# A change to a kernel

A Trainium2 kernel in Tile for eight cores. Each change is traced through the code before it is run; then its result is given, and at the end why.

## The inputs

From the reference program:

~~~python
kernel_name = 'mk_conv_preact_d1_conv_nhwc256_868303'
_drawn_inputs = setup_float32
def setup_float32(seed: int = 0):
    np.random.seed(seed)
    _w = jnp.asarray
    def _rec_inputs():
        import jax
        import jax.numpy as jnp
        _gk = jax.random.key(0)
        x = 7.22e-05 + 1 * jax.random.normal(jax.random.fold_in(_gk, 1), (32, 32, 32, 256), jnp.float32)
        return x
    x = _rec_inputs()
    def _L0_conv_setup():
        import jax, jax.numpy as jnp
        import numpy as np
        C = 256
        key = jax.random.key(0)
        ks = jax.random.split(key, 9)
        B, H, W = (32, 32, 32)
        s = C ** (-0.5)
        inputs = jax.random.normal(ks[0], (B, H, W, C), jnp.float32)
        Wq = jax.random.normal(ks[1], (C, C), jnp.float32) * s
        Wk = jax.random.normal(ks[2], (C, C), jnp.float32) * s
        Wv = jax.random.normal(ks[3], (C, C), jnp.float32) * s
        Wo = jax.random.normal(ks[4], (C, C), jnp.float32) * s
        bq = jnp.zeros((C,), jnp.float32)
        bk = jnp.zeros((C,), jnp.float32)
        bv = jnp.zeros((C,), jnp.float32)
        bo = jnp.zeros((C,), jnp.float32)
        return {'inputs': inputs, 'Wq': Wq, 'bq': bq, 'Wk': Wk, 'bk': bk, 'Wv': Wv, 'bv': bv, 'Wo': Wo, 'bo': bo}
    _L0_conv_all = _L0_conv_setup()
    _L0_conv_in = {k: v for k, v in _L0_conv_all.items() if k in ('Wq', 'bq', 'Wk', 'bk', 'Wv', 'bv', 'Wo', 'bo', )}
    del _L0_conv_all
    return {
        "x": x,
        "L0_conv_Wq": _L0_conv_in["Wq"],
        "L0_conv_bq": _L0_conv_in["bq"],
        "L0_conv_Wk": _L0_conv_in["Wk"],
        "L0_conv_bk": _L0_conv_in["bk"],
        "L0_conv_Wv": _L0_conv_in["Wv"],
        "L0_conv_bv": _L0_conv_in["bv"],
        "L0_conv_Wo": _L0_conv_in["Wo"],
        "L0_conv_bo": _L0_conv_in["bo"],
    }
def setup_float32(seed=0):
    import zlib
    import numpy as np
    out = dict(_drawn_inputs(seed))
    spreads = {'L0_conv_bq': (0.0, 0.8),
     'L0_conv_bk': (0.0, 0.8),
     'L0_conv_bv': (0.0, 0.1),
     'L0_conv_bo': (0.0, 0.1)}
    factors = {}
    for name, (base, spread) in spreads.items():
        noise = np.random.default_rng([zlib.crc32(name.encode()), seed]).standard_normal(out[name].shape)
        drawn = base * np.exp(spread * noise) if base else spread * noise
        out[name] = jnp.asarray(drawn.astype(out[name].dtype))
    for name, factor in factors.items():
        out[name] = (out[name] * factor).astype(out[name].dtype)
    return out
def setup_inputs():
    return {k: jnp.asarray(v).astype(jnp.bfloat16) for k, v in setup_float32(0).items()}
~~~

## The kernel

This version passes the check below.

~~~python
from contextlib import ExitStack
import concourse.bass as bass
import concourse.tile as tile
from concourse import mybir
from concourse.kernels.custom_comms import collective
from concourse.libnrt import (
    PhysicalAddress,
    get_dma_mask_from_physical,
    logical_to_physical_core_id,
)
F32 = mybir.dt.float32
BF16 = mybir.dt.bfloat16
ALU = mybir.AluOpType
ACT = mybir.ActivationFunctionType
ET = mybir.EngineType
N_CORES = 8
B = 4
C = 256
T = 1024
VW = 264
QT = 256
NQ = B * T // 128
DEN_LO, DEN_HI = 1e-25, 1e25
PIECES = [(0, 0, 8), (1, 0, 4), (1, 4, 4), (2, 0, 4), (2, 4, 2), (2, 6, 1), (2, 7, 1)] + [
    (3, j, 1) for j in range(8)]
SOLO = len(PIECES) - 2
UNITS = [(b, q, QT) for b in range(B) for q in range(0, T, QT)][:-1] + [
    (B - 1, T - QT, QT // 2), (B - 1, T - QT // 2, QT // 2)]
def input_shard_spec():
    return {"x": (("core_a", "core_b", "hbm"), None, None, None)}
def _phys(arm, rank):
    base = arm.logical - arm.logical % 8
    return logical_to_physical_core_id(base + rank, arm.node_id_4 & 1, trn_type="TRN2")
def kernel(tc, ins, outs):
    nc = tc.nc
    x, out = ins["x"], outs[0]
    x_rows = x[:, :, :, :].rearrange("b h w c -> b (h w) c")
    x_d = x_rows.rearrange("b (j p) c -> b p j c", p=128)
    out_d = out[:, :, :, :].rearrange("b h w c -> b (h w) c").rearrange(
        "(r b) (j p) c -> b p r j c", b=B, p=128)
    with ExitStack() as es:
        const = es.enter_context(tc.sbuf_pool(name="const", bufs=1))
        big = es.enter_context(tc.sbuf_pool(name="big", bufs=1))
        work = es.enter_context(tc.sbuf_pool(name="work", bufs=2))
        ppool = es.enter_context(tc.sbuf_pool(name="ppool", bufs=3))
        small = es.enter_context(tc.sbuf_pool(name="small", bufs=4))
        ps_s = es.enter_context(tc.psum_pool(name="ps_s", bufs=4))
        ps_o = es.enter_context(tc.psum_pool(name="ps_o", bufs=2))
        ps_p = es.enter_context(tc.psum_pool(name="ps_p", bufs=2))
        xn_all = big.tile([128, B, 8, C], BF16, name="xn_all")
        xT_all = big.tile([128, B, 2, T], BF16, name="xT_all")
        xn = [xn_all[:, b, :, :] for b in range(B)]
        xT = [xT_all[:, b, :, :] for b in range(B)]
        wq = const.tile([128, 2, C], BF16, name="wq")
        wk = const.tile([128, 2, C], BF16, name="wk")
        wv = const.tile([128, 2, C], BF16, name="wv")
        wo = const.tile([128, 2, C], BF16, name="wo")
        bqc = const.tile([128, 2], BF16, name="bqc")
        bvc = const.tile([128, 2], BF16, name="bvc")
        bor = const.tile([1, C], BF16, name="bor")
        for i in range(4):
            nc.sync.dma_start(out=xn[0][:, 2 * i:2 * i + 2, :], in_=x_d[0][:, 2 * i:2 * i + 2, :])
        for t, nm in ((wq, "L0_conv_Wq"), (wk, "L0_conv_Wk"), (wv, "L0_conv_Wv"), (wo, "L0_conv_Wo")):
            nc.sync.dma_start(out=t[:], in_=ins[nm][:, :].rearrange("(k p) c -> p k c", p=128))
        with nc.allow_non_contiguous_dma(reason="256 bias values, one per partition"):
            nc.sync.dma_start(out=bqc[:], in_=ins["L0_conv_bq"][:].rearrange("(e p) -> p e", p=128))
            nc.sync.dma_start(out=bvc[:], in_=ins["L0_conv_bv"][:].rearrange("(e p) -> p e", p=128))
        nc.sync.dma_start(out=bor[:], in_=ins["L0_conv_bo"][None, :])
        for b in range(1, B):
            nc.sync.dma_start_transpose(out=xT[b], in_=x_rows[b])
        for b in range(1, B):
            nc.sync.dma_start(out=xn[b], in_=x_d[b])
        es.enter_context(tc.manual_schedule(engines={ET.PE, ET.DVE, ET.Activation, ET.Pool}))
        warm = const.tile([128, 128], BF16, name="warm")
        nc.vector.memset(warm[:], 0.0)
        ident = const.tile([128, 128], BF16, name="ident")
        nc.gpsimd.memset(ident[:], 1.0)
        nc.gpsimd.affine_select(out=ident[:], in_=ident[:], pattern=[[-1, 128]], base=0,
                                channel_multiplier=1, compare_op=ALU.is_equal, fill=0.0)
        gmat = const.tile([128, 16, 8], F32, name="gmat")
        nc.gpsimd.memset(gmat[:], 1.0 / 8.0)
        nc.gpsimd.affine_select(out=gmat[:], in_=gmat[:], pattern=[[-8, 16], [0, 8]], base=0,
                                channel_multiplier=1, compare_op=ALU.is_ge, fill=0.0)
        nc.gpsimd.affine_select(out=gmat[:], in_=gmat[:], pattern=[[8, 16], [0, 8]], base=7,
                                channel_multiplier=-1, compare_op=ALU.is_ge, fill=0.0)
        gmat0 = const.tile([128, 16, 8], F32, name="gmat0")
        nc.gpsimd.tensor_scalar(gmat0[:], gmat[:], 1.0 / T, None, ALU.mult)
        ones = const.tile([128, 128], BF16, name="ones")
        nc.vector.memset(ones[:], 1.0)
        mhalf = const.tile([128, 2], F32, name="mhalf")
        nc.vector.memset(mhalf[:], -0.5)
        vt = [big.tile([128, 8, VW], BF16, name=f"vt{i}") for i in range(2)]
        for v in vt:
            nc.vector.memset(v[:, :, C:C + 1], 1.0)
        mm = const.tile([128, 2, C], BF16, name="mm")
        wp = const.tile([128, 2, C], BF16, name="wp")
        mm0 = const.tile([128, 2, C], BF16, name="mm0")
        wp0 = const.tile([128, 2, C], BF16, name="wp0")
        rstd0 = const.tile([128, 2], F32, name="rstd0")
        ucol = const.tile([128, 2], F32, name="ucol")
        bb = const.tile([128, C], F32, name="bb")
        bvs = const.tile([128, 2, 128], BF16, name="bvs")
        wT = {}
        def evac(eng, out, in_):
            (nc.scalar.copy if eng is nc.scalar else eng.tensor_copy)(out=out, in_=in_)
        def w_transpose(nm, w, eng, pool=(ps_o, "o")):
            t = const.tile([128, 2, C], BF16, name=f"w{nm}T")
            pt = pool[0].tile([128, 2, C], BF16, name="pt", tag=pool[1])
            for e in range(2):
                for k in range(2):
                    nc.tensor.transpose(pt[:, e, k * 128:(k + 1) * 128],
                                        w[:, k, e * 128:(e + 1) * 128], ident[:])
            evac(eng, t[:], pt[:])
            wT[nm] = t
        def w_product(dst, lt, rt, engs, pool=(ps_o, "o")):
            for c in range(2):
                pm = pool[0].tile([128, C], F32, name="pm", tag=pool[1])
                for e in range(2):
                    nc.tensor.matmul(pm[:], lhsT=lt[:, e, c * 128:(c + 1) * 128],
                                     rhs=rt[:, e, :], start=(e == 0), stop=(e == 1))
                evac(engs[c], dst[:, c, :], pm[:])
        def u_col():
            pu = ps_p.tile([128, 2], F32, name="pu", tag="p")
            for c in range(2):
                for e in range(2):
                    nc.tensor.matmul(pu[:, c:c + 1], lhsT=wT["k"][:, e, c * 128:(c + 1) * 128],
                                     rhs=bqc[:, e:e + 1], start=(e == 0), stop=(e == 1))
            evac(nc.scalar, ucol[:], pu[:])
        def b_row():
            pbb = ps_o.tile([128, C], F32, name="pbb", tag="o")
            for e in range(2):
                nc.tensor.matmul(pbb[:], lhsT=bvs[:, e, :], rhs=wo[:, e, :], start=(e == 0), stop=False)
            nc.tensor.matmul(pbb[:], lhsT=ones[0:1, :], rhs=bor[:], start=False, stop=True)
            nc.vector.tensor_copy(out=bb[:], in_=pbb[:])
        def group(pg, mv, mat, rstd):
            nc.tensor.matmul(pg.rearrange("p a b -> p (a b)"), lhsT=mat[:].rearrange("p a b -> p (a b)"),
                             rhs=mv[:].rearrange("p a b -> p (a b)"), start=True, stop=True)
            g = small.tile([128, 2], F32, name="g")
            nc.vector.tensor_copy(out=g[:], in_=pg[:, :, 0])
            var = small.tile([128, 2], F32, name="var")
            ng = small.tile([128, 2], F32, name="ng")
            nc.vector.tensor_scalar(ng[:], pg[:, :, 0], -1.0, None, ALU.mult)
            for k in range(2):
                nc.vector.scalar_tensor_tensor(var[:, k:k + 1], g[:, k:k + 1], ng[:, k:k + 1], pg[:, k, 1:2],
                                               ALU.mult, ALU.add)
            nc.vector.tensor_scalar(var[:], var[:], 1e-5, 1e-5, ALU.add, ALU.max)
            nc.gpsimd.tensor_tensor(rstd[:], var[:], mhalf[:], ALU.pow)
            return g, ng
        def normalise(b, g, rstd, cols, k):
            nc.vector.tensor_scalar(xT[b][:, k, cols], xT[b][:, k, cols], g[:, k:k + 1], rstd[:, k:k + 1],
                                    ALU.subtract, ALU.mult)
        halves = [slice(0, 512), slice(512, 1024)]
        stats = {}
        def norm_stats(b, k):
            if k == 0:
                stats[b] = small.tile([128, 2, 2, 6], F32, name="st"), small.tile([128, 2, 2], F32, name="mv")
            st, mv = stats[b]
            for h in range(2):
                nc.vector.bn_stats(out=st[:, k, h, :], in_=xT[b][:, k, halves[h]])
            nc.vector.bn_aggr(out=mv[:, k, :], in_=st[:, k, :, :].rearrange("p a b -> p (a b)"))
            if k:
                sq = small.tile([128, 2], F32, name="sq")
                nc.vector.tensor_tensor(sq[:], mv[:, :, 0], mv[:, :, 0], ALU.mult)
                nc.vector.tensor_tensor(mv[:, :, 1], mv[:, :, 1], sq[:], ALU.add)
        def norm_apply(b):
            pg = ps_p.tile([128, 2, 2], F32, name="pg", tag="p")
            rstd = small.tile([128, 2], F32, name="rstd")
            g, _ = group(pg[:], stats[b][1], gmat, rstd)
            for k in range(2):
                normalise(b, g, rstd, slice(0, T), k)
        tT = {}
        def proj_t(b, c, cols, on_dve=False, pool=(ps_p, "p")):
            t = tT[b]
            n = cols.stop - cols.start
            p = pool[0].tile([128, 512], F32, name="pt2", tag=pool[1])
            for k in range(2):
                nc.tensor.matmul(p[:, 0:n], lhsT=(mm if b else mm0)[:, k, c * 128:(c + 1) * 128],
                                 rhs=xT[b][:, k, cols], start=(k == 0), stop=(k == 1))
            if b:
                nc.scalar.activation(out=t[:, c, cols], in_=p[:, 0:n], func=ACT.Identity, bias=ucol[:, c:c + 1])
            elif on_dve:
                nc.vector.tensor_scalar(t[:, c, cols], p[:, 0:n], ucol[:, c:c + 1], rstd0[:, c:c + 1],
                                        ALU.add, ALU.mult)
            else:
                nc.scalar.activation(out=t[:, c, cols], in_=p[:, 0:n], func=ACT.Identity, bias=ur[:, c:c + 1],
                                     scale=rstd0[:, c:c + 1])
        def proj_v(b, jj):
            v = vt[b % 2]
            p = ps_p.tile([128, 2, C], F32, name="pv", tag="p")
            for i in range(2):
                j = 2 * jj + i
                for k in range(2):
                    nc.tensor.matmul(p[:, i, :], lhsT=xT[b][:, k, j * 128:(j + 1) * 128],
                                     rhs=(wp if b else wp0)[:, k, :], start=(k == 0), stop=(k == 1))
            nc.vector.tensor_tensor(v[:, 2 * jj:2 * jj + 2, 0:C], p[:],
                                    bb[:].unsqueeze(1).broadcast_to([128, 2, C]), ALU.add)
        pT = {}
        def scores(u, part):
            b, q, w = UNITS[u]
            ms = 512 // w
            if part == 0:
                pT[u] = ppool.tile([128, 8, w], BF16, name="pT", tag="pT")
            p = ps_s.tile([128, ms, w], F32, name="ps", tag="ps")
            for i in range(ms):
                m = ms * part + i
                for k in range(2):
                    nc.tensor.matmul(p[:, i, :], lhsT=xT[b][:, k, m * 128:(m + 1) * 128],
                                     rhs=tT[b][:, k, q:q + w], start=(k == 0), stop=(k == 1))
            nc.scalar.activation(out=pT[u][:, ms * part:ms * (part + 1), :], in_=p[:], func=ACT.Exp, scale=1.0 / 16.0)
        recv = [big.tile([128, N_CORES, nj, C], BF16, name=f"recv{i}") for i, (_, _, nj) in enumerate(PIECES)]
        y = [r[:, 0, :, :] for r in recv]
        y_at = {8 * b + j + d: (i, d) for i, (b, j, nj) in enumerate(PIECES) for d in range(nj)}
        rinv = const.tile([128, NQ], F32, name="rinv")
        def attend(u, i):
            b, q, _ = UNITS[u]
            p = ps_o.tile([128, C + 1], F32, name="po", tag="o")
            for m in range(8):
                nc.tensor.matmul(p[:], lhsT=pT[u][:, m, i * 128:(i + 1) * 128],
                                 rhs=vt[b % 2][:, m, 0:C + 1], start=(m == 0), stop=(m == 7))
            j = q // 128 + i
            n = 8 * b + j
            piece, d = y_at[n]
            r = rinv[:, n:n + 1]
            nc.vector.reciprocal(out=r, in_=p[:, C:C + 1])
            nc.vector.scalar_tensor_tensor(y[piece][:, d, :], p[:, 0:C], r, xn[b][:, j, :],
                                           ALU.mult, ALU.add)
            return piece if d == PIECES[piece][2] - 1 else None
        flag = const.tile([128, 1], BF16, name="flag")
        flags = const.tile([128, N_CORES, 1], BF16, name="flags")
        unsafe = const.tile([1, 1], mybir.dt.int32, name="unsafe")
        def check_send():
            kept = const.tile([128, NQ], F32, name="kept")
            same = const.tile([128, NQ], F32, name="same")
            nc.vector.tensor_scalar(kept[:], rinv[:], 1.0 / DEN_HI, 1.0 / DEN_LO, ALU.max, ALU.min)
            with nc.allow_low_precision("counts up to 32"):
                nc.vector.scalar_tensor_tensor(same[:], kept[:], 1.0, rinv[:], ALU.mult, ALU.is_equal,
                                               accum_out=flag[:])
            cc = state["cc"]
            cc.remote_dma_broadcast_einops(flags[:], flag[:], remote_sem=cc.sems[-1], repeat="R p f -> S p R f")
        def check_recv():
            cc = state["cc"]
            cc.wait_inc(cc.sems[-1], 16, acquire=[flags[:]])
            pf = ps_o.tile([1, N_CORES], F32, name="pf", tag="o")
            nc.tensor.matmul(pf[:], lhsT=ones[:, 0:1], rhs=flags[:, :, 0], start=True, stop=True)
            count = small.tile([1, 1], F32, name="count")
            nc.vector.reduce_sum(out=count[:], in_=pf[:], axis=mybir.AxisListType.X)
            nc.vector.tensor_scalar(unsafe[:], count[:], float(N_CORES * 128 * NQ), None, ALU.not_equal)
            return nc.values_load(unsafe[0:1, 0:1])
        y_all = nc.dram_tensor("y_all", [B * T, C], BF16)
        g_all = nc.dram_tensor("g_all", [N_CORES * B * T, C], BF16)
        def exact():
            v = vt[0]
            for k in range(2):
                nc.vector.tensor_scalar(xT[0][:, k, :], xT[0][:, k, :], rstd0[:, k:k + 1], None, ALU.mult)
            with tc.For_i(0, B) as b:
                with tc.For_i(0, 8) as n:
                    p = ps_p.tile([128, C], F32, name="pv", tag="p")
                    for k in range(2):
                        nc.tensor.matmul(p[:], lhsT=xT_all[:, bass.ds(b, 1), k, bass.ds(n * 128, 128)].rearrange("p a c -> p (a c)"), rhs=wp[:, k, :],
                                         start=(k == 0), stop=(k == 1))
                    nc.vector.tensor_tensor(v[:, bass.ds(n, 1), 0:C].rearrange("p a c -> p (a c)"), p[:], bb[:],
                                            ALU.add)
                with tc.For_i(0, 8) as n:
                    tt = small.tile([128, 2, 128], BF16, name="tt", bufs=1)
                    p = ps_p.tile([128, 2, 128], F32, name="pt2", tag="p")
                    for c in range(2):
                        for k in range(2):
                            nc.tensor.matmul(p[:, c, :], lhsT=mm[:, k, c * 128:(c + 1) * 128],
                                             rhs=xT_all[:, bass.ds(b, 1), k, bass.ds(n * 128, 128)].rearrange("p a c -> p (a c)"), start=(k == 0), stop=(k == 1))
                        nc.vector.tensor_scalar(tt[:, c, :], p[:, c, :], ucol[:, c:c + 1], None, ALU.add)
                    p = [ps_s.tile([128, 512], F32, name="ps", tag="ps") for _ in range(2)]
                    top = small.tile([128, 2], F32, name="top")
                    for h in range(2):
                        for k in range(2):
                            nc.tensor.matmul(p[h][:], lhsT=tt[:, k, :],
                                             rhs=xT_all[:, bass.ds(b, 1), k, h * 512:(h + 1) * 512].rearrange("p a c -> p (a c)"),
                                             start=(k == 0), stop=(k == 1))
                        nc.vector.reduce_max(out=top[:, h:h + 1], in_=p[h][:], axis=mybir.AxisListType.X)
                    low = small.tile([128, 1], F32, name="low")
                    nc.vector.tensor_scalar(low[:], top[:, 0:1], top[:, 1:2], -1.0 / 16.0, ALU.max, ALU.mult)
                    pp = ppool.tile([128, 8, QT], BF16, name="pT")
                    for h in range(2):
                        nc.scalar.activation(out=pp[:, 2 * h:2 * h + 2, :],
                                             in_=p[h][:].rearrange("p (a c) -> p a c", c=QT),
                                             func=ACT.Exp, bias=low[:], scale=1.0 / 16.0)
                    row = pp[:].rearrange("p a b -> p (a b)")
                    pt = ps_p.tile([128, T], BF16, name="px", tag="p")
                    for m in range(8):
                        nc.tensor.transpose(pt[:, m * 128:(m + 1) * 128], row[:, m * 128:(m + 1) * 128], ident[:])
                    nc.vector.tensor_copy(out=row[:, T:2 * T], in_=pt[:])
                    po = ps_o.tile([128, C + 1], F32, name="po", tag="o")
                    for m in range(8):
                        nc.tensor.matmul(po[:], lhsT=row[:, T + m * 128:T + (m + 1) * 128],
                                         rhs=v[:, m, 0:C + 1], start=(m == 0), stop=(m == 7))
                    r = small.tile([128, 1], F32, name="r")
                    nc.vector.reciprocal(out=r[:], in_=po[:, C:C + 1])
                    yy = small.tile([128, C], BF16, name="yy", bufs=1)
                    nc.vector.scalar_tensor_tensor(yy[:], po[:, 0:C], r[:], xn_all[:, bass.ds(b, 1), bass.ds(n, 1), :].rearrange("p b a c -> p (b a c)"), ALU.mult, ALU.add)
                    nc.gpsimd.dma_start(out=y_all[bass.ds(n * 128 + b * T, 128), :], in_=yy[:])
            collective(tc, "AllGather", ALU.bypass, groups, [y_all[:, :]], [g_all[:, :]])
            nc.gpsimd.dma_start(out=out[:, :, :, :].rearrange("b h w c -> (b h w) c"), in_=g_all[:, :])
        groups = [list(range(N_CORES))]
        near, far = range(1, 4), range(4, 8)
        state = {"stack": ExitStack()}
        def ship(i):
            if i == 0:
                state["cc"] = state["stack"].enter_context(tc.collective(
                    replica_groups=groups, shared_outs=[r[:, 1:, :, :] for r in recv] + [flags[:]],
                    sems=2 * len(PIECES) - SOLO + 2))
            cc = state["cc"]
            b, j, nj = PIECES[i]
            sem = {r: cc.sems[i if i < SOLO else 2 * i - SOLO + (r in far)] for r in range(1, 8)}
            for arm in tc.SwitchCoreId([ET.Pool, ET.SP] + [ET.Activation] * (i >= SOLO), n=256):
                rank = arm.logical % 8
                if rank:
                    dst = _phys(arm, 0)
                    pa = PhysicalAddress.from_phys(dst, node_id=arm.node_id_4)
                    cc.remote_dma(recv[i][:, rank, :, :].rearrange("p a b -> p (a b)"),
                                  y[i].rearrange("p a b -> p (a b)"),
                                  remote_sem=sem[rank], local_sem=cc.sems[-2], pid=pa.pnc, routing_id=pa.rid,
                                  dma_engine_mask=get_dma_mask_from_physical(arm.pa.phys, dst))
                else:
                    if i == 0:
                        cc.wait_entry_barrier(synchronizes=[recv[0][:, 1:, :, :]])
                    if i >= SOLO:
                        nc.scalar.dma_start(out=out_d[b][:, 0, j:j + nj, :], in_=y[i])
                    for ranks in (range(1, 8),) if i < SOLO else (near, far):
                        total = sum(bin(get_dma_mask_from_physical(_phys(arm, r), arm.pa.phys)).count("1")
                                    for r in ranks)
                        cc.wait_inc(sem[ranks[0]], total, acquire=[recv[i][:, ranks[0]:ranks[-1] + 1, :, :]])
                        if i < SOLO:
                            ranks = range(N_CORES)
                        if nj > 2:
                            for r in ranks:
                                nc.sync.dma_start(out=out_d[b][:, r, j:j + nj, :], in_=recv[i][:, r, :, :])
                        else:
                            for d in range(nj):
                                nc.sync.dma_start(out=out_d[b][:, ranks[0]:ranks[-1] + 1, j + d, :],
                                                  in_=recv[i][:, ranks[0]:ranks[-1] + 1, d, :])
        def sent():
            cc = state["cc"]
            for arm in tc.SwitchCoreId([ET.Pool], n=256):
                if arm.logical % 8:
                    mask = get_dma_mask_from_physical(arm.pa.phys, _phys(arm, 0))
                    cc.wait_inc(cc.sems[-2], bin(mask).count("1") * len(PIECES),
                                acquire_for_writing=y, block_collective=True)
        pw = ps_o.tile([128, 128], F32, name="pw", tag="o")
        for i in range(18):
            nc.tensor.matmul(pw[:], lhsT=warm[:], rhs=warm[:], start=True, stop=True)
        gr = [ps_p.tile([128, 512], F32, name="gr", tag="p") for _ in range(2)]
        for j in range(8):
            for k in range(2):
                xk = xn[0][:, j, k * 128:(k + 1) * 128]
                nc.tensor.matmul(gr[k][:, 0:128], lhsT=xk, rhs=xk, start=(j == 0), stop=False)
                nc.tensor.matmul(gr[k][:, 128:129], lhsT=xk, rhs=ones[:, 0:1], start=False, stop=(j == 7))
        mv0 = small.tile([128, 2, 2], F32, name="mv0")
        junk = small.tile([128, 128], F32, name="junk", bufs=1)
        for k in range(2):
            nc.vector.scalar_tensor_tensor(junk[:], gr[k][:, 0:128], 1.0, ident[:], ALU.mult, ALU.mult,
                                           accum_out=mv0[:, k, 1:2])
            nc.vector.tensor_copy(out=mv0[:, k, 0:1], in_=gr[k][:, 128:129])
        px = {}
        def x_transpose(h, k, pool):
            px[h, k] = pool[0].tile([128, 512], BF16, name="px", tag=pool[1])
            for j in range(4):
                nc.tensor.transpose(px[h, k][:, j * 128:(j + 1) * 128],
                                    xn[0][:, 4 * h + j, k * 128:(k + 1) * 128], ident[:])
        def centre(h, k):
            if k:
                nc.vector.tensor_scalar(xT[0][:, k, halves[h]], px[h, k][:], g[:, k:k + 1], None, ALU.subtract)
            else:
                nc.scalar.activation(out=xT[0][:, k, halves[h]], in_=px[h, k][:], func=ACT.Identity,
                                     bias=ng[:, k:k + 1])
        def x_scale(dst, src, k, eng):
            if eng is nc.scalar:
                nc.scalar.activation(out=dst[:, k, :], in_=src[:, k, :], func=ACT.Identity, scale=rstd0[:, k:k + 1])
            else:
                eng.tensor_scalar(dst[:, k, :], src[:, k, :], rstd0[:, k:k + 1], None, ALU.mult)
        s_pool, o_pool, p_pool = (ps_s, "ps"), (ps_o, "o"), (ps_p, "p")
        w_transpose("q", wq, nc.scalar)
        w_transpose("k", wk, nc.scalar)
        x_transpose(0, 1, s_pool)
        nc.gpsimd.tensor_copy(out=bvs[:], in_=bvc[:].unsqueeze(2).broadcast_to([128, 2, 128]))
        g, ng = group(gr[0][:, 256:260].rearrange("p (a b) -> p a b", a=2), mv0, gmat0, rstd0)
        w_transpose("v", wv, nc.scalar)
        x_transpose(0, 0, s_pool)
        centre(0, 1)
        w_product(mm, wT["q"], wT["k"], (nc.scalar, nc.vector), s_pool)
        centre(0, 0)
        u_col()
        x_transpose(1, 1, o_pool)
        x_transpose(1, 0, o_pool)
        w_product(wp, wT["v"], wo, (nc.vector, nc.vector), p_pool)
        x_scale(mm0, mm, 0, nc.scalar)
        x_scale(mm0, mm, 1, nc.vector)
        ur = small.tile([128, 2], F32, name="ur")
        nc.vector.tensor_tensor(ur[:], ucol[:], rstd0[:], ALU.mult)
        centre(1, 1)
        centre(1, 0)
        for k in range(2):
            x_scale(wp0, wp, k, nc.gpsimd)
        tT[0] = work.tile([128, 2, T], BF16, name="tT")
        quarters = [slice(0, 256), slice(256, 512)]
        for cols, pool in zip(quarters + halves[1:], (s_pool, s_pool, p_pool)):
            for c in range(2):
                proj_t(0, c, cols, c == 1, pool)
            if cols is quarters[1]:
                b_row()
        for i in range(4):
            scores(0, i)
            proj_v(0, i)
        def attend_ship(u, i):
            piece = attend(u, i)
            if piece is not None:
                ship(piece)
        last = B * T // QT - 2
        for u in range(last):
            b, q = divmod(u, B)
            nxt = b + 1 < B
            for i in range(2):
                scores(u + 1, 2 * i)
                if nxt and q == 1 and i == 1:
                    norm_apply(b + 1)
                if u + 1 == last and i == 1:
                    break
                scores(u + 1, 2 * i + 1)
                if nxt and q >= 2:
                    if q == 2 and i == 0:
                        tT[b + 1] = work.tile([128, 2, T], BF16, name="tT")
                    for e in range(2):
                        if q == 2:
                            proj_t(b + 1, e, halves[i])
                        else:
                            proj_v(b + 1, 2 * i + e)
                attend_ship(u, i)
                if nxt and q == 0:
                    norm_stats(b + 1, i)
        pieces = []
        for s, a in (((last, 3), (last - 1, 1)), (None, (last, 0)), ((last + 1, 0), (last, 1)),
                     ((last + 1, 1), None), ((last + 2, 0), None), ((last + 2, 1), None),
                     (None, (last + 1, 0)), (None, (last + 2, 0))):
            if a is not None:
                pieces.append(attend(*a))
            if s is not None:
                scores(*s)
            if s is None or s[0] < last + 1 or s == (last + 2, 1):
                for piece in pieces:
                    ship(piece)
                pieces = []
        check_send()
        sent()
        bad = check_recv()
        state["stack"].close()
        with tc.If(bad != 0, preferred_fallthrough_block=False):
            exact()
~~~

## The check

Each version is built for the chip and then run in the instruction-level simulator with its race detector on. The run must end, and the outputs must be finite and agree with the reference within bounds. A version can fail by a data race, a semaphore race, a deadlock, NaN or inf, wrong values, a read of memory that it has not written, or a refusal by the build. The simulator fills memory that was never written with NaN and refuses most reads of bytes that still belong to an earlier tile. Tile gives a tile its slot at its first write; tiles of one tag take their slots in the order in which the code first writes them, while other ready work may be reordered; a deadlock over slots is found when the kernel is built. The race detector takes semaphore waits and drains, with what follows from them, as order. Queue order serves between TensorE's matmuls and transposes, except in the row-tile case below; on another engine it does not order a compute instruction's write after an earlier compute instruction's read, whatever the distance. It also counts as data races, when nothing orders them, two engines on one PSUM bank and 32-partition quadrant, reads included; two matmuls from different row tiles of one tiling mode into one bank and quadrant; and two Pool instructions in which different Q7 cores both read or both write the same 16 partitions, the cores being counted from each operand's start partition. A wait on an engine's compute instruction covers its earlier compute instructions. Most reads of SBUF or PSUM bytes last written under another tensor's name are refused, padding included.

## Change 1, to the kernel above

~~~diff
--- before.py
+++ after.py
@@ -57,7 +57,7 @@
         wo = const.tile([128, 2, C], BF16, name="wo")
         bqc = const.tile([128, 2], BF16, name="bqc")
         bvc = const.tile([128, 2], BF16, name="bvc")
-        bor = const.tile([1, C], BF16, name="bor")
+        bor = const.tile([128, C], BF16, name="bor")
         for i in range(4):
             nc.sync.dma_start(out=xn[0][:, 2 * i:2 * i + 2, :], in_=x_d[0][:, 2 * i:2 * i + 2, :])
         for t, nm in ((wq, "L0_conv_Wq"), (wk, "L0_conv_Wk"), (wv, "L0_conv_Wv"), (wo, "L0_conv_Wo")):
@@ -65,7 +65,7 @@
         with nc.allow_non_contiguous_dma(reason="256 bias values, one per partition"):
             nc.sync.dma_start(out=bqc[:], in_=ins["L0_conv_bq"][:].rearrange("(e p) -> p e", p=128))
             nc.sync.dma_start(out=bvc[:], in_=ins["L0_conv_bv"][:].rearrange("(e p) -> p e", p=128))
-        nc.sync.dma_start(out=bor[:], in_=ins["L0_conv_bo"][None, :])
+        nc.sync.dma_start(out=bor[:], in_=ins["L0_conv_bo"][None, :].broadcast_to([128, C]))
         for b in range(1, B):
             nc.sync.dma_start_transpose(out=xT[b], in_=x_rows[b])
         for b in range(1, B):
@@ -112,13 +112,15 @@
                                         w[:, k, e * 128:(e + 1) * 128], ident[:])
             evac(eng, t[:], pt[:])
             wT[nm] = t
-        def w_product(dst, lt, rt, engs, pool=(ps_o, "o")):
+        def w_product(lt, rt, pool=(ps_o, "o")):
+            out = []
             for c in range(2):
                 pm = pool[0].tile([128, C], F32, name="pm", tag=pool[1])
                 for e in range(2):
                     nc.tensor.matmul(pm[:], lhsT=lt[:, e, c * 128:(c + 1) * 128],
                                      rhs=rt[:, e, :], start=(e == 0), stop=(e == 1))
-                evac(engs[c], dst[:, c, :], pm[:])
+                out.append(pm)
+            return out
         def u_col():
             pu = ps_p.tile([128, 2], F32, name="pu", tag="p")
             for c in range(2):
@@ -129,9 +131,8 @@
         def b_row():
             pbb = ps_o.tile([128, C], F32, name="pbb", tag="o")
             for e in range(2):
-                nc.tensor.matmul(pbb[:], lhsT=bvs[:, e, :], rhs=wo[:, e, :], start=(e == 0), stop=False)
-            nc.tensor.matmul(pbb[:], lhsT=ones[0:1, :], rhs=bor[:], start=False, stop=True)
-            nc.vector.tensor_copy(out=bb[:], in_=pbb[:])
+                nc.tensor.matmul(pbb[:], lhsT=bvs[:, e, :], rhs=wo[:, e, :], start=(e == 0), stop=(e == 1))
+            nc.vector.tensor_tensor(bb[:], pbb[:], bor[:], ALU.add)
         def group(pg, mv, mat, rstd):
             nc.tensor.matmul(pg.rearrange("p a b -> p (a b)"), lhsT=mat[:].rearrange("p a b -> p (a b)"),
                              rhs=mv[:].rearrange("p a b -> p (a b)"), start=True, stop=True)
@@ -347,18 +348,29 @@
         pw = ps_o.tile([128, 128], F32, name="pw", tag="o")
         for i in range(18):
             nc.tensor.matmul(pw[:], lhsT=warm[:], rhs=warm[:], start=True, stop=True)
-        gr = [ps_p.tile([128, 512], F32, name="gr", tag="p") for _ in range(2)]
-        for j in range(8):
-            for k in range(2):
-                xk = xn[0][:, j, k * 128:(k + 1) * 128]
-                nc.tensor.matmul(gr[k][:, 0:128], lhsT=xk, rhs=xk, start=(j == 0), stop=False)
-                nc.tensor.matmul(gr[k][:, 128:129], lhsT=xk, rhs=ones[:, 0:1], start=False, stop=(j == 7))
+        gr = ps_p.tile([128, 512], F32, name="gr", tag="p")
+        sm = ps_p.tile([128, 512], F32, name="sm", tag="p")
         mv0 = small.tile([128, 2, 2], F32, name="mv0")
-        junk = small.tile([128, 128], F32, name="junk", bufs=1)
-        for k in range(2):
-            nc.vector.scalar_tensor_tensor(junk[:], gr[k][:, 0:128], 1.0, ident[:], ALU.mult, ALU.mult,
-                                           accum_out=mv0[:, k, 1:2])
-            nc.vector.tensor_copy(out=mv0[:, k, 0:1], in_=gr[k][:, 128:129])
+        xsq, junk = vt[1][:, :, 0:128], vt[1][:, 0, 128:256]
+        def total(col, lhsT, first=False, final=False):
+            nc.tensor.matmul(sm[:, col:col + 1], lhsT=lhsT, rhs=ones[:, 0:1], start=first, stop=final)
+        def squares(i):
+            for j in (2 * i, 2 * i + 1):
+                total(1, xsq[:, j, :], final=(j == 7))
+        for i in range(4):
+            pair = xn[0][:, 2 * i:2 * i + 2, 0:128]
+            nc.vector.tensor_tensor(xsq[:, 2 * i:2 * i + 2, :], pair, pair, ALU.mult)
+            for j in (2 * i, 2 * i + 1):
+                total(0, xn[0][:, j, 0:128], first=(j == 0))
+                xk = xn[0][:, j, 128:256]
+                nc.tensor.matmul(gr[:, 0:128], lhsT=xk, rhs=xk, start=(j == 0), stop=(j == 7))
+                total(2, xk)
+            if i:
+                squares(i - 1)
+        squares(3)
+        nc.vector.scalar_tensor_tensor(junk, gr[:, 0:128], 1.0, ident[:], ALU.mult, ALU.mult,
+                                       accum_out=mv0[:, 1, 1:2])
+        nc.scalar.copy(out=mv0[:].rearrange("p a b -> p (a b)")[:, 0:3], in_=sm[:, 0:3])
         px = {}
         def x_transpose(h, k, pool):
             px[h, k] = pool[0].tile([128, 512], BF16, name="px", tag=pool[1])
@@ -372,39 +384,39 @@
                 nc.scalar.activation(out=xT[0][:, k, halves[h]], in_=px[h, k][:], func=ACT.Identity,
                                      bias=ng[:, k:k + 1])
         def x_scale(dst, src, k, eng):
-            if eng is nc.scalar:
-                nc.scalar.activation(out=dst[:, k, :], in_=src[:, k, :], func=ACT.Identity, scale=rstd0[:, k:k + 1])
-            else:
-                eng.tensor_scalar(dst[:, k, :], src[:, k, :], rstd0[:, k:k + 1], None, ALU.mult)
+            eng.tensor_scalar(dst[:, k, :], src[:, k, :], rstd0[:, k:k + 1], None, ALU.mult)
         s_pool, o_pool, p_pool = (ps_s, "ps"), (ps_o, "o"), (ps_p, "p")
         w_transpose("q", wq, nc.scalar)
         w_transpose("k", wk, nc.scalar)
+        nc.gpsimd.tensor_copy(out=bvs[:], in_=bvc[:].unsqueeze(2).broadcast_to([128, 2, 128]))
+        g, ng = group(sm[:, 256:260].rearrange("p (a b) -> p a b", a=2), mv0, gmat0, rstd0)
         x_transpose(0, 1, s_pool)
-        nc.gpsimd.tensor_copy(out=bvs[:], in_=bvc[:].unsqueeze(2).broadcast_to([128, 2, 128]))
-        g, ng = group(gr[0][:, 256:260].rearrange("p (a b) -> p a b", a=2), mv0, gmat0, rstd0)
-        w_transpose("v", wv, nc.scalar)
         x_transpose(0, 0, s_pool)
         centre(0, 1)
-        w_product(mm, wT["q"], wT["k"], (nc.scalar, nc.vector), s_pool)
         centre(0, 0)
+        pm = w_product(wT["q"], wT["k"], s_pool)
+        evac(nc.scalar, mm[:, 0, :], pm[0][:])
+        evac(nc.vector, mm[:, 1, :], pm[1][:])
+        w_transpose("v", wv, nc.scalar)
         u_col()
         x_transpose(1, 1, o_pool)
-        x_transpose(1, 0, o_pool)
-        w_product(wp, wT["v"], wo, (nc.vector, nc.vector), p_pool)
-        x_scale(mm0, mm, 0, nc.scalar)
+        x_transpose(1, 0, p_pool)
+        x_scale(mm0, mm, 0, nc.vector)
         x_scale(mm0, mm, 1, nc.vector)
         ur = small.tile([128, 2], F32, name="ur")
         nc.vector.tensor_tensor(ur[:], ucol[:], rstd0[:], ALU.mult)
         centre(1, 1)
         centre(1, 0)
-        for k in range(2):
-            x_scale(wp0, wp, k, nc.gpsimd)
         tT[0] = work.tile([128, 2, T], BF16, name="tT")
         quarters = [slice(0, 256), slice(256, 512)]
         for cols, pool in zip(quarters + halves[1:], (s_pool, s_pool, p_pool)):
             for c in range(2):
                 proj_t(0, c, cols, c == 1, pool)
             if cols is quarters[1]:
+                pm = w_product(wT["v"], wo)
+                for k in range(2):
+                    nc.scalar.activation(out=wp0[:, k, :], in_=pm[k][:], func=ACT.Identity, scale=rstd0[:, k:k + 1])
+                    evac(nc.scalar, wp[:, k, :], pm[k][:])
                 b_row()
         for i in range(4):
             scores(0, i)
~~~

### Trace

1. The hunks, in order.
 - `bor` grows from `[1, C]` to `[128, C]`, filled by one DMA with a broadcast DRAM source.
 - `w_product` loses its evacuation and returns two PSUM tiles.
 - `b_row` drops the `ones[0:1, :]` matmul and adds `bor` on VectorE.
 - The statistics of batch 0 use one `gr` tile and one `sm` tile (tag "p"), with `xsq` and `junk` placed inside `vt[1]`.
 - `x_scale` becomes `eng.tensor_scalar` only.
 - The prologue is reordered: `group` precedes the x transposes, `px[1, 0]` moves to tag "p", and the v product moves to tag "o" behind quarter 1. ScalarE now writes `wp0` and `wp`.

2. `bor`. Per partition it holds 256 bf16 = 512 B, as before, and the old F32 `junk` of 512 B disappears, so space does not grow. The DMA source is `[None, :].broadcast_to([128, C])`: step 0 over 128 rows and a contiguous last dim. The Trainium skill's DMA page allows a source to repeat, and each destination element is named once. In `b_row`, `nc.vector.tensor_tensor(bb[:], pbb[:], bor[:], ALU.add)` has one PSUM and one SBUF input, within the limit of one PSUM tensor input. Every partition gets the full bias row, so `bb` equals the old sum. The accumulation now runs from `start=(e == 0)` to `stop=(e == 1)`, two matmuls.

3. Do the three columns of `sm` accumulate properly, though only one matmul has `start`? First trip, i=0: j=0 runs `total(0, ..., first=True)`, clearing the bits of the whole bank on all four quadrants and writing column 0. Then `gr` starts in its own bank, and `total(2, xk)` finds a clear bit in column 2 and overwrites. At j=1 both columns add. At i=1, `squares(0)` runs `total(1, ...)` for j=0, finds column 1 clear and overwrites; j=1 adds. At i=2, `squares(1)` covers j=2,3. At i=3, columns 0 and 2 receive j=6,7, and `squares(2)` adds j=4,5. After the loop `squares(3)` adds j=6,7. Each column has eight terms and no second `start` falls among them. The Trainium skill's PSUM page describes this first idiom: one `first_mm` in the bank, disjoint columns afterwards. Columns 0 and 2 never see `stop`, but on the chip that flag has no effect.

4. Are the columns placed properly in `mv0`? Its flat order is (k, s): 0 = sum of k=0, 1 = square sum of k=0, 2 = sum of k=1, 3 = square sum of k=1. `nc.scalar.copy(... [:, 0:3], in_=sm[:, 0:3])` fills 0, 1 and 2 from columns 0 (channels 0:128), 1 (`xsq`) and 2 (channels 128:256). `accum_out=mv0[:, 1, 1:2]` fills 3 with the diagonal of `gr`, the square sum of channels 128:256. All four are written before `group` reads them on TensorE, a recorded dependency on both writers. The two writers touch disjoint bytes, 0–11 and 12–15.

5. Precision: squares rounded to bf16 have relative errors near 2^-9 apiece, and a group averages 8192 of them. The variance barely moves. The accumulator of the diagonal remains F32 in `mv0`; only the thrown-away product is bf16. `check_send` wraps its accumulation, into a BF16 `flag`, whereas here the sum is F32. The printed lines do not show whether the builder looks at the main output; that leaves a small doubt.

6. `vt[1]` as scratch. Rows are 264 wide: `xsq` takes 0:128, `junk` takes row 0 columns 128:256, and the ones column sits at 256. They are disjoint, so the memset ones survive. All reads of `xsq` are under the tile `vt1`, after its own VectorE write. The next writer is `proj_v(1, ...)`, covering 0:256. TensorE's reads of `xsq` must finish first: Tile tracks that write after read, and the chain exists anyway, since `sm` feeds ScalarE, `mv0`, `group`, and then everything that precedes batch 1.

7. `sm` reuse for `group(sm[:, 256:260]...)`: its `start=True` clears bits, not data, and its rhs `mv0` requires the ScalarE copy to be done. So no bank conflict arises between that copy and the TensorE write. VectorE reads of `pg` follow the matmul.

8. Slots of tag "p", two. `sm` is first written before `gr` although declared after it. Then `pu` needs one of the two to be released, and `px[1, 0]` the other. `sm` ends with `group`'s VectorE reads, `gr` with the diagonal instruction; both stand earlier than `u_col`. The halves[1] projections then need `pu` evacuated (ScalarE, earlier) and `centre(1, 0)`, issued before `tT[0]`. No cycle.

9. Slots of tag "o", two: `pw`, pt q, pt k, pt v, `px[1, 1]`, then `pm[0]`, `pm[1]`, `pbb`. `pm[0]` follows the v evacuation; `pm[1]` follows `centre(1, 1)`; `pbb` follows both ScalarE reads of `pm[0]`. Each release comes from an instruction earlier in the code, and manual order keeps it ahead. Tag "ps", four: `px[0, 1]`, `px[0, 0]`, two `pm`; quarter 0 waits for the two centres, quarter 1 for the two `mm` evacuations, all issued before.

10. Engine order. ScalarE: `sm` copy, q, k, `centre(0, 0)`, `mm[:, 0]`, v, `ucol`, `centre(1, 0)`, the quarters' projections, `wp0`/`wp`, the halves[1] projection. `centre(0, 0)` needs `ng`, which VectorE makes after `group`'s matmul; that matmul stands behind the q and k transposes, whose needed evacuations precede. VectorE: squares, diagonal, `group`, `centre(0, 1)`, `mm[:, 1]`, scalings. The scalings wait on GpSimd's `pow`, whose operands come only from earlier VectorE work.

11. New operands. `x_scale(mm0, mm, 0, nc.vector)` reads ScalarE's `mm[:, 0]`, a cross-engine dependency that Tile handles. The ScalarE activation from `pm[k]` with `scale=rstd0[:, k:k + 1]` has the form of the one removed, with its input in PSUM, legal for ScalarE. Partition of `wp0[:, k, :]` is channel k·128+p, matching `rstd0`'s column k. `wp` is still written, for batches 1–3 and `exact()`. GpSimd loses its `wp0` work and touches no PSUM.

12. Names: `total` in `ship` is a local there and does not call the new helper. No remaining call passes `dst` to `w_product`, and every `x_scale` call uses VectorE.

13. Weighing: no fault was met. The riskiest new access is the accumulation of three columns in `sm` with one clear, closed by `first=(j == 0)` on column 0 being issued first in the bank; next is `vt[1]` as scratch, closed by its disjoint columns and by the dependency chain through `mv0`. What remains is an unseen builder check on the bf16 `junk` or the broadcast DMA. The forecast is a pass.

Verdict before the run: it passes the check (chance of passing: 87 in 100).

### Result

The version passed the check.

## Why change 1 passed

A near version deadlocked:

~~~text
concourse.bass_interp.DeadlockException: Deadlock detected!
Tile pbb_351 (needed by I-352, InstMatmult from kernel.py::134) is waiting for a slot of tag 'o' of pool 'ps_o' (bufs=2); all of that tag's slots are held by pm_343, pm_346.
If the tiles on a line above must be live at the same time, raise bufs= for their tag or give some of them another tag.
Core 0, ins I-353, InstMatmult from kernel.py::134 deadlocked waiting for instruction I-352, InstMatmult from kernel.py::134 to start in instruction I-353
Core 0, ins I-354, InstTensorTensor from kernel.py::135 deadlocked waiting for instruction I-353, InstMatmult from kernel.py::134 to complete in instruction I-354
[cut]
~~~

From that version to this one:

~~~diff
--- before.py
+++ after.py
@@ -417,7 +417,6 @@
                 for k in range(2):
                     nc.scalar.activation(out=wp0[:, k, :], in_=pm[k][:], func=ACT.Identity, scale=rstd0[:, k:k + 1])
+                    evac(nc.scalar, wp[:, k, :], pm[k][:])
                 b_row()
-        for k in range(2):
-            evac(nc.scalar, wp[:, k, :], pm[k][:])
         for i in range(4):
             scores(0, i)
~~~

The easiest place to break was tag "o" of `ps_o`, with two slots. `w_product(wT["v"], wo)` now returns two live PSUM tiles from that tag, and `b_row()` directly afterwards needs a third, `pbb`. A tile's slot returns only after its last accessor, and these engines run under `tc.manual_schedule`, so code order stands.

In the passing version both readers of each `pm`, the `wp0` activation and `evac(nc.scalar, wp[:, k, :], pm[k][:])`, stand in the loop before `b_row()`. Both slots are therefore released by ScalarE instructions that precede `pbb`'s first matmul and depend on nothing after it.

The near version read `pm` for `wp` only in a second loop after the whole projection loop. Its message says `pbb` waits for a slot of tag 'o' while "all of that tag's slots are held by pm_343, pm_346". The printed code closes the cycle: those late copies stand on ScalarE behind the halves[1] projections' evacuation, whose matmuls stand on TensorE behind `pbb`'s. The cut message does not print that link.

The rule comes from the message and from Tile's slot handling. In the kernel before the change, `w_product` evacuated each tile itself before returning, so no caller could hold both slots.

The trace in hindsight. The forecast was right. Step 9 decided it: "`pbb` follows both ScalarE reads of `pm[0]`", with each release earlier in the code; it is the exact condition that the near version broke.

Step 10 also holds where it puts `group`'s matmul behind the q and k transposes: the calls stand in the order q, k, `group`. 

The pass settles the doubt of step 5 about the builder and bf16 `junk`, and the broadcast DMA named in step 13. The three-column accumulation in `sm` passed in the simulator; a chip was not run.

To carry over. When a helper stops evacuating its PSUM tiles and returns them, check under a manual schedule that every later reader of each returned tile stands before the next first write of the same tag that needs that tile's slot.
